# A change to a kernel

A Trainium2 kernel in raw Bass. Each change is traced through the code before it is run; then its result is given, and at the end why.

## The inputs

The reference program's inputs, by name, type and shape:

~~~text
x: float32 [4, 512, 128]
ctx_1024: float32 [4, 77, 128]
mask_SxS_bc0: bool [512, 512]
mask_BxS2_if0: int32 [4, 77]
L0_xattn_Wq: float32 [128, 128]
L0_xattn_Wk: float32 [128, 128]
L0_xattn_Wv: float32 [128, 128]
L0_xattn_hist_W: float32 [128, 256]
L0_xattn_hist_b: float32 [256]
L0_xattn_hist_ln_g: float32 [256]
L0_xattn_hist_ln_b: float32 [256]
L0_xattn_ctx_W1: float32 [256, 64]
L0_xattn_ctx_b1: float32 [64]
L0_xattn_ctx_W2: float32 [64, 1]
L0_xattn_ctx_b2: float32 [1]
L0_xattn_kg_W1: float32 [256, 128]
L0_xattn_kg_b1: float32 [128]
L0_xattn_kg_ln_g: float32 [128]
L0_xattn_kg_ln_b: float32 [128]
L0_xattn_kg_W2: float32 [128, 144]
L0_xattn_kg_b2: float32 [144]
L0_xattn_proj_W: float32 [128, 128]
L0_xattn_proj_b: float32 [128]
L0_ffn_Wfc_s: float32 [128, 512]
L0_ffn_bfc_s: float32 [512]
L0_ffn_Wproj_s: float32 [512, 128]
L0_ffn_bproj_s: float32 [128]
L0_ffn_Wr: float32 [128, 8]
L0_ffn_Wfc: float32 [8, 128, 512]
L0_ffn_bfc: float32 [8, 512]
L0_ffn_Wproj: float32 [8, 512, 128]
L0_ffn_bproj: float32 [8, 128]
L1_xattn_Wk: float32 [128, 128]
L1_xattn_bk: float32 [128]
L1_xattn_Wv: float32 [128, 128]
L1_xattn_bv: float32 [128]
L1_xattn_Wq: float32 [128, 128]
L1_xattn_bq: float32 [128]
L1_xattn_Woff: float32 [80, 128]
L1_xattn_boff: float32 [80]
L1_xattn_Wo: float32 [128, 128]
L1_xattn_bo: float32 [128]
L1_ffn_gate_w: float32 [8, 128]
L1_ffn_expert_bias: float32 [8]
L1_ffn_w1: float32 [8, 128, 352]
L1_ffn_w2: float32 [8, 352, 128]
L1_ffn_w3: float32 [8, 128, 352]
L2_xattn_wq: float32 [128, 128]
L2_xattn_wk: float32 [128, 128]
L2_xattn_wv: float32 [128, 128]
L2_xattn_wo: float32 [128, 128]
L2_ffn_W1: float32 [8, 128, 512]
L2_ffn_b1: float32 [8, 512]
L2_ffn_W2: float32 [8, 512, 128]
L2_ffn_b2: float32 [8, 128]
L2_ffn_Wr: float32 [128, 8]
L2_ffn_br: float32 [8]
L3_xattn_W_qkv: float32 [128, 384]
L3_xattn_W_proj: float32 [128, 128]
L3_xattn_b_proj: float32 [128]
L3_ffn_w_q: float32 [128, 1024]
L3_ffn_keys: float32 [8, 32, 2, 64]
L3_ffn_w_down: float32 [8192, 128]
L3_ffn_w_up: float32 [8192, 128]
~~~

## The kernel

This version passes the check below. Parts that the changes do not touch are left out, as marked.

~~~python
from contextlib import ExitStack
import numpy as np
import concourse.bass as bass
from concourse import mybir
ALU = mybir.AluOpType
ACT = mybir.ActivationFunctionType
F32 = mybir.dt.float32
F32R = mybir.dt.float32r
BF16 = mybir.dt.bfloat16
U32 = mybir.dt.uint32
I32 = mybir.dt.int32
U8 = mybir.dt.uint8
AX_X = mybir.AxisListType.X
P = 128
B, T, D = 4, 512, 128
NT = T // P
S2 = 77
H, HD = 16, 8
EPS = 1e-5
SCALE = HD ** -0.5
NK = 5
E = 8
# ... lines 23 to 25 left out
R = 103
RT = -(-T // R)
RI = R + 2
# ... lines 29 to 31 left out
PKH, PKN, PKD = 8, 32, 64
class Chain:
    def __init__(self, eng, sem):
        self.eng, self.sem, self.n = eng, sem, 0
    def link(self, ins):
        self.n += 1
        ins.then_inc(self.sem, 1)
        self.eng.wait_ge(self.sem, self.n)
def build(nc, A, out, stop_after=99):
    with ExitStack() as ctx:
# ... lines 42 to 45 left out
        def sem(name):
            return ctx.enter_context(nc.semaphore(name))
# ... lines 48 to 53 left out
        iota_k = sb("iota_k", [P, PKN])
# ... lines 55 to 67 left out
        wqkv0 = sb("wqkv0", [P, 3 * D]); wp0 = sb("wp0", [P, D])
        wq0, wk0, wv0 = (wqkv0[:, i * D:i * D + D] for i in range(3))
        pb0 = sb("pb0", [P, D])
        wa = [{n: sb(f"w{n}{i}", [P, D]) for n in "qkvo"} for i in (1, 2, 3)]
        woff = sb("woff", [P, H * NK]); boff = sb("boff", [P, H * NK])
        bq1 = sb("bq1", [P, 1]); bk1 = sb("bk1", [P, 1]); bv1 = sb("bv1", [P, D])
        bo1 = sb("bo1", [P, D]); bo3 = sb("bo3", [P, D])
# ... lines 75 to 77 left out
        w1_0 = sb("w1_0", [P, E + 1, HID]); w2_0 = sb("w2_0", [P, E + 1, 4, D])
        b1_0 = sb("b1_0", [P, E + 1, 4]); bs0 = sb("bs0", [P, 1]); b2_0 = sb("b2_0", [E, D])
        w1_1 = sb("w1_1", [P, E, HID1]); w3_1 = sb("w3_1", [P, E, HID1]); w2_1 = sb("w2_1", [P, E, 3, D])
        w1_2 = sb("w1_2", [P, E, HID]); w2_2 = sb("w2_2", [P, E, 4, D])
        b1_2 = sb("b1_2", [P, E, 4]); b2_2 = sb("b2_2", [E, D])
        wcomb = sb("wcomb", [P, 2 * PKH * PKN])
# ... lines 84 to 87 left out
        is_causal = sb("is_causal", [1, 1], I32)
        x = sb("x", [P, NT, D]); xn = sb("xn", [P, NT, D])
# ... lines 90 to 99 left out
        def carve(*shape, rows=P, dt=F32):
            n = int(np.prod(shape))
            v = arena[0:rows, at[0]:at[0] + n]
            at[0] += n
            assert at[0] <= ARENA, at[0]
            if dt is not F32:
                v = v.bitcast(dt)
            names = "abcd"[:len(shape)]
            if len(shape) > 1:
                v = v.rearrange(f"p ({' '.join(names)}) -> p {' '.join(names)}",
                                **{n_: s for n_, s in zip(names, shape)})
            return v
        done = sem("done")
        ln_stats = sem("ln_stats"); ln_mean = sem("ln_mean"); ln_rstd = sem("ln_rstd")
        ln_xn = sem("ln_xn"); ln_turned = sem("ln_turned"); ln_xnT = sem("ln_xnT")
        x_new = sem("x_new")
        dve_chain = sem("dve_chain"); act_chain = sem("act_chain"); pool_chain = sem("pool_chain")
        x_in = sem("x_in"); x_out = sem("x_out"); batch_in = sem("batch_in")
        loop_sems = [ln_stats, ln_mean, ln_rstd, ln_xn, ln_turned, ln_xnT, x_new, dve_chain,
                     act_chain, pool_chain, x_in, x_out, batch_in]
        def lsem(name):
            s = sem(name)
            loop_sems.append(s)
            return s
        W = {k: sem("w_" + k) for k in ("attn0", "misc", "ffn0", "ffn1", "ffn2", "last", "kgen", "keep", "p3")}
# ... lines 125 to 130 left out
        ctx_sb = carve(B, D, rows=S2)
        histw = carve(2 * D)
        histb = carve(2 * D, rows=S2); histg = carve(2 * D, rows=S2); histlb = carve(2 * D, rows=S2)
        cw1 = carve(2, 64); cb1 = carve(64, rows=S2); cw2 = carve(64, rows=S2); cb2 = carve(1, rows=S2)
        kw1 = carve(2, D); kb1 = carve(D, rows=B); kg = carve(D, rows=B); kb = carve(D, rows=B)
        kw2 = carve(H * 9); kb2 = carve(H * 9, rows=B)
        eh = carve(B, 2 * D, rows=S2); ehT = carve(B, 2, S2)
# ... lines 138 to 140 left out
        kh = carve(D, rows=B); khT = carve(B); kst = carve(6, rows=B); kmv = carve(2, rows=B)
        krs = carve(1, rows=B); kp = carve(H, 9, rows=B); kmx = carve(H, rows=B)
        wqt = carve(8, D); keyd = carve(8, 2 * PKN)
        m77 = carve(B, S2, dt=I32)
# ... lines 145 to 153 left out
        p_const = sem("p_const"); p_pe = sem("p_pe"); p_dve = sem("p_dve"); p_act = sem("p_act")
        p_dvec = sem("p_dvec"); p_pool = sem("p_pool"); p_poolc = sem("p_poolc")
        p_far = sem("p_far"); p_kk = sem("p_kk"); p_flag = sem("p_flag"); p_end = sem("p_end")
        with nc.Block() as block:
            @block.sync
            def _(sp):
# ... lines 160 to 162 left out
                row = lambda v, n: v.rearrange("(a n) -> a n", a=1).to_broadcast([n, v.shape[0]])
# ... lines 164 to 191 left out
                ld("misc", m77, A["mask2"].rearrange("(a b) s -> a b s", a=1).to_broadcast([P, B, S2]))
# ... lines 193 to 244 left out
            def _(pool):
# ... lines 246 to 255 left out
                for c in range(8):
                    p_, hp = c // 4, c % 4
                    for u in range(2):
                        pool.dma_start(keyd[64 * u:64 * u + 64, c, PKN * u:PKN * u + PKN],
# ... lines 260 to 277 left out
                ch.link(nc.gpsimd.iota(iota_k[:, :], [[1, PKN]], base=-PKN, channel_multiplier=0, **fl))
# ... lines 279 to 288 left out
            def _(pe):
# ... lines 290 to 323 left out
                for c in range(2):
                    mm = nc.tensor.matmul(ps[0:B, 0, 0:D], ccT[:, c, :], kw1[:, c, :], start=c == 0, stop=c == 1)
# ... lines 326 to 349 left out
            def _(dve):
# ... lines 351 to 373 left out
                nc.vector.tensor_tensor(aw1, ps[0:S2, 5, 0:B * 64].rearrange("p (b n) -> p b n", b=B),
                                        cb1.unsqueeze(1).to_broadcast([S2, B, 64]), ALU.add).then_inc(p_dve, 1)
                dve.wait_ge(p_act, 2)
                ch.link(nc.vector.tensor_tensor(aw1, aw1, cw2.unsqueeze(1).to_broadcast([S2, B, 64]), ALU.mult))
# ... lines 378 to 387 left out
                ch.link(nc.vector.tensor_tensor(kh, ps[0:B, 0, 0:D], kb1, ALU.add))
# ... lines 389 to 398 left out
                nc.vector.tensor_tensor(kp, kp, kmx.unsqueeze(2).to_broadcast([B, H, 9]), ALU.subtract)\
# ... lines 400 to 403 left out
                nc.vector.tensor_tensor(kp, kp, kmx.unsqueeze(2).to_broadcast([B, H, 9]), ALU.mult)\
# ... lines 405 to 417 left out
                for gg in range(4):
                    for dx in range(3):
                        dst = kk[:, gg * 3 + dx, :].rearrange("b (r q) -> b r q", r=4)[:, :, 0:24]
                        last = nc.vector.tensor_copy(dst.rearrange("b r (y d) -> b r y d", y=3),
                                                     kp4[:, gg, :, :, dx].unsqueeze(3).to_broadcast([B, 4, 3, HD]))
# ... lines 423 to 443 left out
            def _(act):
                act.wait_ge(p_dvec, 6 * B)
                nc.scalar.activation(eh, eh, ACT.Gelu).then_inc(p_act, 1)
                act.wait_ge(p_dve, 4)
                nc.scalar.activation(aw1, aw1, ACT.Gelu).then_inc(p_act, 1)
# ... lines 449 to 455 left out
                nc.scalar.activation(kh, kh, ACT.Gelu).then_inc(p_act, 1)
                act.wait_ge(p_pe, 9)
                nc.scalar.copy(khT, ps[:, 1, 0:B]).then_inc(p_act, 1)
                act.wait_ge(p_dve, 11)
                nc.scalar.activation(kp, kp, ACT.Exp).then_inc(p_act, 1)
        at[0] = 0
        oT = carve(T)
        qT = carve(RT * R + 2)
        kT0 = carve(T); v0 = carve(NT, D)
        qm = carve(RT * R + 2); band = carve(3, R)
        sc = carve(2, T + 2); pr = carve(2, T); pT = carve(2, 4, R)
        at_out = carve(RT, D); mx = carve(8); rs = carve(RT); rr = carve(RT)
        at[0] = T
        q3 = carve(4, T)
        kpad = carve(T + 2); kc = carve(T); km = carve(4, T)
        near = at[0]
        pt = carve(2, 1280)
        end = at[0]
        at[0] = near
        ks = carve(4, D); prod = carve(9, D); near_dots = carve(9, H); nearw = carve(2, 9, H)
        at[0] = end
        v9 = carve(NT, H, HD + 1); vm = carve(NT, D)
        e01 = carve(NT, 2, H); mA = carve(NT, H); mz = carve(NT, P)
        osb = carve(NT, H, HD + 1); den = carve(NT, H); num = carve(NT, D); tmp = carve(NT, D)
        at[0] = 0
        qTx = carve(T); kTx = carve(S2); vx = carve(D, rows=S2); kbd = carve(H, S2)
        ox = carve(D); oTx = carve(P)
        ssm = carve(2, H); srs = carve(H)
        branch = at[0]
        sx = carve(2, H, S2); aT = carve(H, P, rows=S2); smx = carve(H)
        at[0] = branch
        HG = 4
        NG = H // HG
        ofq = carve(NT, H * NK)
        hat = carve(3, HG, NK, S2)
        hsc = carve(HG, NK, S2)
        hw = carve(HG, NK, S2)
        psc = carve(H, NK); pmx = carve(H)
        aTs = carve(2, HG, P, rows=S2)
        at[0] = branch + NT * H * NK
        offs = carve(NT, H * NK); off_i = carve(NT, H * NK, dt=I32); off_t = carve(NT, H * NK)
        at[0] = 0
# ... lines 498 to 506 stand in the diff
        f = {n: lsem("f_" + n) for n in ("up", "act", "hg", "gb", "xs", "down", "y", "ysb", "yt")}
        a = {n: lsem("a_" + n) for n in ("proj", "q", "kv", "s", "sub", "exp", "p", "turn", "aT", "o", "osb",
                                         "ot", "otsb", "y", "off", "aT_even")}
        s1 = {n: lsem("s1_" + n) for n in ("ix", "pos", "abs", "hat", "sc", "used", "shift", "exp", "w", "turn", "aT", "pv",
                                           "osb", "ot", "otsb", "y")}
        k = {n: lsem("k_" + n) for n in ("sim", "idx", "dot", "act")}
        i0 = {n: lsem("i0_" + n) for n in ("qm", "s", "a", "c", "m", "p", "t", "pt", "o", "n", "mb", "turn", "oT", "y")}
        i1 = {n: lsem("i1_" + n) for n in ("nmm", "nsb", "ne", "q", "qsb", "k", "ksb", "kc", "kmr", "km", "amm", "amax",
                                           "mz", "mt", "q3m", "bmm", "exp", "pv", "osb", "e", "ee", "num", "turn")}
        bnk = lambda i: ps[:, i, :]
        HS = [(0, 6), (6, 12), (12, 16)]
        U0 = 4 * (E + 1)
        NX = (1, 2, 6, 7, 11, 12, 16, 20)[min(stop_after, 7)]
        causal = nc.values_load(is_causal[0:1, 0:1], min_val=0, max_val=1)
        with nc.Fori(0, B) as b:
            with nc.Block() as block:
                @block.sync
                def _(sp):
                    sp.dma_start(x[:, :, :], A["x"][bass.ds(b, 1)].rearrange("a (t p) d -> p (a t) d", p=P))\
                        .then_inc(x_in, 16)
                @block.gpsimd
                def _(pool):
                    ch = Chain(pool, pool_chain)
                    norm_pool(nc, pool, ch, 0, ln_mean, ln_rstd, mv, rstd, neghalf)
                @block.vector
                def _(dve):
                    nc.vector.tensor_copy(kernb[:, :], kern[:, bass.ds(b, 1), :].rearrange("p a n -> p (a n)"))
                    nc.vector.tensor_copy(ctxTb[:, :], ctxT[:, bass.ds(b, 1), :].rearrange("p a n -> p (a n)"))
                    nc.vector.tensor_copy(lenb[:, 0:1], len1[:, bass.ds(b, 1)])
                    nc.vector.tensor_copy(lenb[:, 1:2], rlen1[:, bass.ds(b, 1)])
                    dve.wait_ge(x_in, 16)
                    norm_vector(nc, dve, 0, x, xn, stats, mv, rstd, ln_stats, ln_mean, ln_rstd, ln_xn)
                @block.tensor
                def _(pe):
                    norm_tensor(nc, pe, 0, xn, ident, bnk(0), ln_xn, ln_turned)
                @block.scalar
                def _(act):
                    norm_scalar(nc, act, 0, xnT, bnk(0), ln_turned, ln_xnT)
            clear_sems(loop_sems)
            with nc.If(causal >= 1):
                with nc.Block() as block:
                    G = 4
# ... lines 549 to 700 left out
                    def _(dve):
                        ch = Chain(dve, dve_chain)
                        def keys(gg):
# ... lines 704 to 706 left out
                            w = lambda dx: wcol[:, gg * 3 + dx, bass.ds(b, 1)]
# ... lines 708 to 717 left out
                        def near_scores(t):
# ... lines 719 to 721 left out
                            for q_, k_, c in PAIRS:
                                ins = nc.vector.tensor_tensor(prod[:, n:n + c, :], ks[:, k_:k_ + c, :],
                                                              ps[:, s + q_, 0:P].unsqueeze(1).to_broadcast([P, c, D]), ALU.mult)
                                n += c
                            ch.link(ins)
# ... lines 727 to 729 left out
                            ch.link(nc.vector.tensor_tensor(p2, nearw, near_dots.unsqueeze(1).to_broadcast([P, 2, 9, H]), ALU.mult))
# ... lines 731 to 735 left out
                        def maxima(gg):
                            flat = ps[:, 0:3, :].rearrange("p b n -> p (b n)")
                            for r in range(4):
                                h_ = 4 * gg + r
                                dve.wait_ge(i1["amm"], h_ + 1)
                                for t, o in ((3, 0), (2, 512), (0, 896), (1, 1024)):
                                    ins = nc.vector.tensor_reduce(mA[:, t, h_:h_ + 1], flat[:, o:o + P * t + P], AX_X, ALU.max)
                                ins.then_inc(i1["amax"], 1)
# ... lines 744 to 766 left out
                        for j, n, dy, dx, c in NEARW:
                            ins = nc.vector.tensor_copy(nearw[:, j, n:n + c, :], kw[:, dy, dx:dx + c, :])
                        ch.link(ins)
# ... lines 770 to 783 left out
                        nc.vector.tensor_tensor(e01, e01, mA.unsqueeze(2).to_broadcast([P, NT, 2, H]), ALU.subtract)\
# ... lines 785 to 791 left out
                        wide = lambda v: v.unsqueeze(3).to_broadcast([P, NT, H, HD])
# ... lines 793 to 798 left out
            with nc.Else():
# ... lines 800 to 823 left out
                with nc.Fori(0, H) as h:
                    with nc.Block() as block:
                        @block.vector
                        def _(dve):
                            ch = Chain(dve, dve_chain)
                            nc.vector.tensor_scalar(qm, qT, headmask[:, bass.ds(h, 1)], None, ALU.mult)\
                                .then_inc(i0["qm"], 1)
                            for dx in range(3):
                                for dy in range(3):
                                    w = kernb[0:RI, bass.ds(h * 9 + (dy * 3 + dx), 1)]
# ... lines 834 to 836 left out
                                    else:
                                        ins = nc.vector.scalar_tensor_tensor(band[0:RI, dx, :], shift[0:RI, dy, 0:R], w,
                                                                             band[0:RI, dx, :], ALU.mult, ALU.add)
                                        if dy == 2:
                                            ins.then_inc(i0["qm"], 1)
                                        else:
                                            ch.link(ins)
                            def finish(t):
# ... lines 845 to 850 left out
                                nc.vector.tensor_scalar(at_out[0:R, t, bass.ds(h * HD, HD)],
# ... lines 852 to 870 left out
                        def _(pe):
# ... lines 872 to 877 left out
                            def pv(t):
# ... lines 879 to 886 left out
                                for c in range(4):
                                    mm = nc.tensor.matmul(ps[0:R, 6, t * HD:t * HD + HD], pT[:, t % 2, c, :],
                                                          v0[:, c, bass.ds(h * HD, HD)], start=c == 0, stop=c == 3)
# ... lines 890 to 908 left out
                                act.wait_ge(i0["m"], t + 1)
                                nc.scalar.activation(pr[0:R, t % 2, :], pr[0:R, t % 2, :], ACT.Exp, bias=mx[0:R, t:t + 1],
                                                     scale=SCALE, accum_out=rs[0:R, t:t + 1]).then_inc(i0["p"], 1)
                    clear_sems(loop_sems)
                with nc.Block() as block:
                    @block.tensor
                    def _(pe):
                        for t in range(RT):
                            n = min(R, T - R * t)
                            mm = nc.tensor.transpose(ps[:, 0, R * t:R * t + n], at_out[0:n, t, :], ident[0:n, 0:n])
                        mm.then_inc(i0["turn"], 1)
                    @block.scalar
                    def _(act):
                        act.wait_ge(i0["turn"], 1)
                        nc.scalar.copy(oT, bnk(0))
                clear_sems(loop_sems)
            with nc.Block() as block:
                LN = dict(x=x, xn=xn, stats=stats, mv=mv, rstd=rstd, ln_stats=ln_stats, ln_mean=ln_mean,
                          ln_rstd=ln_rstd, ln_xn=ln_xn)
                @block.sync
                def _(sp):
                    sp.wait_ge(x_new, NX)
                    sp.dma_start(out[bass.ds(b, 1)].rearrange("a (t p) d -> p (a t) d", p=P), x[:, :, :])\
                        .then_inc(x_out, 16)
                    sp.wait_ge(x_out, 16)
                @block.gpsimd
                def _(pool):
                    ch = Chain(pool, pool_chain)
                    norm = lambda n: norm_pool(nc, pool, ch, n, ln_mean, ln_rstd, mv, rstd, neghalf)
                    for n in range(min(7, stop_after)):
                        norm(n)
                        if n == 1:
                            pool.wait_ge(s1["ix"], 1)
                            for u in range(NT * NG):
                                t, hg = u // NG, u % NG
                                if u >= 3:
                                    pool.wait_ge(s1["w"], u - 2)
                                nc.gpsimd.tensor_tensor(
                                    hat[:, u % 3, :, :, :].rearrange("p h k j -> p (h k) j"),
                                    iota_j[:, :].unsqueeze(1).to_broadcast([P, HG * NK, S2]),
                                    ofq[:, t, hg * HG * NK:(hg + 1) * HG * NK].unsqueeze(2).to_broadcast([P, HG * NK, S2]),
                                    ALU.subtract).then_inc(s1["pos"], 1)
# ... lines 951 to 959 stand in the diff
                    nx = [0]
                    def norm(n):
                        if nx[0]:
                            dve.wait_ge(x_new, nx[0])
                        norm_vector(nc, dve, n, **LN)
                    def add_x(ins):
                        nx[0] += 1
                        ins.then_inc(x_new, 1)
                    def gates(n):
                        dve.wait_ge(g["log"], n + 1)
                        lg = ps[:, 7, 0:NT * E].rearrange("p (t e) -> p t e", t=NT)
                        if n == 2:
                            ch.link(nc.vector.tensor_tensor(glog[:, :, :], lg, gb[:, 1:2, :].to_broadcast([P, NT, E]), ALU.add))
                        else:
                            ch.link(nc.vector.tensor_copy(glog[:, :, :], lg))
                        ch.link(nc.vector.tensor_reduce(gs[:, :], glog[:, :, :], AX_X, ALU.max))
                        nc.vector.tensor_tensor(glog[:, :, :], glog[:, :, :], gs[:, :].unsqueeze(2).to_broadcast([P, NT, E]),
                                                ALU.subtract).then_inc(g["max"], 1)
                        dve.wait_ge(g["exp"], n + 1)
                        ch.link(nc.vector.tensor_reduce(gs[:, :], glog[:, :, :], AX_X, ALU.add))
                        ch.link(nc.vector.reciprocal(gr[:, :], gs[:, :]))
                        ch.link(nc.vector.tensor_tensor(glog[:, :, :], glog[:, :, :], gr[:, :].unsqueeze(2).to_broadcast([P, NT, E]),
                                                        ALU.mult))
                        pick = glog
                        if n == 1:
                            pick = gsel
                            ch.link(nc.vector.tensor_tensor(gsel[:, :, :], glog[:, :, :], gb[:, 0:1, :].to_broadcast([P, NT, E]),
                                                            ALU.add))
                        for t in range(NT):
                            ins = nc.vector.max(gtop[:, t, :], pick[:, t, :])
                            ins.then_inc(dve_chain, 1)
                            ch.n += 1
                        dve.wait_ge(dve_chain, ch.n)
                        for t in range(NT):
                            ins = nc.vector.max_index(gidx[:, t, :], gtop[:, t, :], pick[:, t, :])
                            ins.then_inc(dve_chain, 1)
                            ch.n += 1
                        dve.wait_ge(dve_chain, ch.n)
                        ch.link(nc.vector.tensor_copy(gidf[:, :, :], gidx[:, :, 0:2]))
                        for j in range(2):
                            ins = nc.vector.tensor_tensor(gm[:, j, :, :], iota_e[:, :].unsqueeze(1).to_broadcast([P, NT, E]),
                                                          gidf[:, :, j:j + 1].to_broadcast([P, NT, E]), ALU.is_equal)
                            ins.then_inc(dve_chain, 1)
# ... lines 1003 to 1006 left out
                        if n != 1:
# ... lines 1008 to 1010 left out
                            mul = nc.vector.tensor_tensor(gate[:, :, :], gate[:, :, :],
                                                          gr[:, :].unsqueeze(2).to_broadcast([P, NT, E]), ALU.mult)
# ... lines 1013 to 1025 left out
                    def keys_values(i):
# ... lines 1027 to 1037 left out
                        nc.vector.tensor_tensor(kbd, kTx.unsqueeze(1).to_broadcast([P, H, S2]),
                                                headmask[:, :].unsqueeze(2).to_broadcast([P, H, S2]), ALU.mult)\
                            .then_inc(a["kv"], 1)
                    def offsets():
# ... lines 1042 to 1044 left out
                        bc = lambda v: v.unsqueeze(1).to_broadcast([P, NT, H * NK])
                        ch.link(nc.vector.tensor_tensor(o3, pso, bc(boff[:, :]), ALU.add))
                        ch.link(nc.vector.tensor_tensor(o3, o3, bc(ref_k[:, :, :].rearrange("p h k -> p (h k)")), ALU.add))
                        ch.link(nc.vector.tensor_tensor(o3, o3, loc[:, :].unsqueeze(2).to_broadcast([P, NT, H * NK]), ALU.add))
# ... lines 1049 to 1061 left out
                        ch.link(nc.vector.tensor_scalar(tmp, tmp, 0.0, m, ALU.is_ge, ALU.mult))
                        ch.link(nc.vector.tensor_tensor(o3, o3, tmp, ALU.subtract))
                        ch.link(nc.vector.tensor_scalar(o3, o3, 1.0 / (S2 - 1), 2.0, ALU.mult, ALU.mult))
                        ch.link(nc.vector.tensor_scalar(o3, o3, -1.0, 1.0, ALU.add, ALU.add))
                        ch.link(nc.vector.tensor_scalar(o3, o3, float(S2), -1.0, ALU.mult, ALU.add))
                        nc.vector.tensor_scalar(o3, o3, 0.5, None, ALU.mult).then_inc(s1["ix"], 1)
                    def point_scores(u):
                        hs = slice(u % NG * HG, u % NG * HG + HG)
                        dve.wait_ge(s1["sc"], u + 1)
                        dve.wait_ge(s1["hat"], u + 1)
                        s3 = ps[:, 1 + u % NG, 0:HG * S2].rearrange("p (h s) -> p h s", h=HG)
                        nc.vector.tensor_tensor(hsc, hat[:, u % 3, :, :, :], s3.unsqueeze(2).to_broadcast([P, HG, NK, S2]),
                                                ALU.mult).then_inc(s1["used"], 1)
                        dve.wait_ge(s1["used"], u + 1)
                        if u >= NG:
                            dve.wait_ge(s1["w"], u - NG + 1)
                        ch.link(nc.vector.tensor_reduce(psc[:, hs, :], hsc, AX_X, ALU.add))
                        ch.link(nc.vector.tensor_reduce(pmx[:, hs], psc[:, hs, :], AX_X, ALU.max))
                        nc.vector.tensor_tensor(psc[:, hs, :], psc[:, hs, :], pmx[:, hs].unsqueeze(2).to_broadcast([P, HG, NK]),
                                                ALU.subtract).then_inc(s1["shift"], 1)
                    def point_weights(u):
                        hs = slice(u % NG * HG, u % NG * HG + HG)
                        dve.wait_ge(s1["exp"], u + 1)
                        ch.link(nc.vector.tensor_reduce(ssm[:, u // NG % 2, hs], psc[:, hs, :], AX_X, ALU.add))
                        if u:
                            dve.wait_ge(s1["turn"], u)
                        nc.vector.tensor_tensor(hw, hat[:, u % 3, :, :, :],
                                                psc[:, hs, :].unsqueeze(3).to_broadcast([P, HG, NK, S2]), ALU.mult)\
                            .then_inc(s1["w"], 1)
                    def sampled_out(t):
                        ch.link(nc.vector.reciprocal(srs, ssm[:, t % 2, :]))
                        dve.wait_ge(s1["pv"], (t + 1) * NG)
                        if t:
                            dve.wait_ge(s1["ot"], t)
                        nc.vector.tensor_tensor(ox.rearrange("p (h d) -> p h d", h=H),
                                                ps[:, 0, 0:P].rearrange("p (h d) -> p h d", h=H),
                                                srs.unsqueeze(2).to_broadcast([P, H, HD]), ALU.mult).then_inc(s1["osb"], 1)
                    def sampled_attention():
                        keys_values(0)
                        offsets()
                        point_scores(0)
                        for u in range(NT * NG):
# ... lines 1104 to 1110 stand in the diff
                    def soft(i, t):
                        n = NT * (i - 1) + t
                        dve.wait_ge(a["s"], n + 1)
                        for j, (h0, h1) in enumerate(HS):
                            s3 = ps[:, 2 + j, 0:(h1 - h0) * S2].rearrange("p (h s) -> p h s", s=S2)
                            ch.link(nc.vector.tensor_reduce(smx[:, h0:h1], s3, AX_X, ALU.max))
                            if j == 0 and n >= 2:
                                dve.wait_ge(a["turn"], 4 * (n - 1))
                            ins = nc.vector.tensor_tensor(sx[:, n % 2, h0:h1, :], s3, smx[:, h0:h1].unsqueeze(2)
                                                          .to_broadcast([P, h1 - h0, S2]), ALU.subtract)
                            if j == 2:
                                ins.then_inc(a["sub"], 1)
                    def attend(i, t):
                        n = NT * (i - 1) + t
                        dve.wait_ge(a["exp"], n + 1)
                        ch.link(nc.vector.tensor_reduce(ssm[:, 0, :], sx[:, n % 2, :, :], AX_X, ALU.add))
                        ch.link(nc.vector.reciprocal(srs, ssm[:, 0, :]))
                        for q in (1, 3):
                            dve.wait_ge(a["turn"], 4 * n + q + 1)
                            nc.vector.tensor_copy(aT[:, 4 * q:4 * q + 4, :], ps[0:S2, 5 + q % 2, :]
                                                  .rearrange("p (h c) -> p h c", h=4)).then_inc(a["aT"], 1)
                        dve.wait_ge(a["o"], n + 1)
                        nc.vector.tensor_tensor(ox.rearrange("p (h d) -> p h d", h=H),
                                                ps[:, 0, 0:P].rearrange("p (h d) -> p h d", h=H),
                                                srs.unsqueeze(2).to_broadcast([P, H, HD]), ALU.mult).then_inc(a["osb"], 1)
                    def attention(i):
                        keys_values(i)
                        soft(i, 0)
                        for t in range(NT):
                            if t + 1 < NT:
                                soft(i, t + 1)
# ... lines 1142 to 1180 stand in the diff
                    add_x(nc.vector.tensor_tensor(x[:, :, :], x[:, :, :], pb0[:, :].unsqueeze(1).to_broadcast([P, NT, D]), ALU.add))
                    if stop_after >= 1:
                        norm(0)
                        gates(0)
                        for u in range(4 * (E + 1)):
                            if u >= 4:
                                dve.wait_ge(f["act"], u + 1)
                                dve.wait_ge(f["gb"], u // 4)
                                nc.vector.tensor_tensor(hb[:, u % 4, :], hb[:, u % 4, :], ps[:, 5 + u // 4 % 2, :], ALU.mult)\
                                    .then_inc(f["hg"], 1)
                        add_ffn(0)
                    if stop_after >= 2:
                        norm(1)
                        sampled_attention()
                    if stop_after >= 3:
                        norm(2)
                        gates(1)
                        for e in range(E):
                            dve.wait_ge(f["gb"], E + e + 1)
                            if e >= 2:
                                dve.wait_ge(f["up"], U0 + 2 * 3 * (e - 1))
                            nc.vector.tensor_tensor(xs[:, e % 2, :], xnT, ps[:, 5 + e % 2, :], ALU.mult).then_inc(f["xs"], 1)
                            for c in range(3):
                                u = 3 * e + c
                                n = CH1[c][1]
                                dve.wait_ge(f["act"], U0 + u + 1)
                                dve.wait_ge(f["up"], U0 + 2 * u + 2)
                                nc.vector.tensor_tensor(hb[0:n, u % 4, :], hb[0:n, u % 4, :], ps[0:n, 2 + u % 2, :], ALU.mult)\
                                    .then_inc(f["hg"], 1)
                        add_ffn(1)
                    if stop_after >= 4:
                        norm(3)
                        attention(1)
                    if stop_after >= 5:
                        norm(4)
                        gates(2)
                        for u in range(4 * E):
                            dve.wait_ge(f["act"], U0 + 3 * E + u + 1)
                            dve.wait_ge(f["gb"], 2 * E + u // 4 + 1)
                            nc.vector.tensor_tensor(hb[:, u % 4, :], hb[:, u % 4, :], ps[:, 5 + u // 4 % 2, :], ALU.mult)\
                                .then_inc(f["hg"], 1)
                        add_ffn(2)
# ... lines 1223 to 1228 left out
                    assert nx[0] == NX, nx[0]
                @block.tensor
                def _(pe):
                    def norm(n):
                        norm_tensor(nc, pe, n, xn, ident, bnk(0), ln_xn, ln_turned)
# ... lines 1234 to 1244 left out
                    def gate_rows(n, e):
# ... lines 1246 to 1251 left out
                        for t in range(NT):
                            mm = nc.tensor.transpose(ps[:, 5 + e % 2 if n else 5 + (e + 1) % 2, t * P:t * P + P],
                                                     gate[:, t, e:e + 1].to_broadcast([P, P]), ident[:, :])
# ... lines 1255 to 1283 left out
                    def sampled_attention():
# ... lines 1285 to 1291 left out
                        def scores(u):
                            t, hg = u // NG, u % NG
                            if t:
                                pe.wait_ge(s1["used"], u - NG + 1)
# ... lines 1296 to 1309 left out
                        def values(u):
                            t, hg = u // NG, u % NG
# ... lines 1312 to 1326 left out
                        for u in range(NG):
                            scores(u)
                        for u in range(NT * NG):
                            t, hg = u // NG, u % NG
                            turned(u)
                            if t + 1 < NT:
                                scores(u + NG)
# ... lines 1334 to 1339 left out
                        values(NT * NG - 1)
# ... lines 1341 to 1458 left out
                    if stop_after >= 7:
                        norm(6)
                        for t in range(NT):
                            if t >= 2:
                                pe.wait_ge(k["idx"], t - 1)
# ... lines 1464 to 1466 left out
                def _(act):
# ... lines 1468 to 1480 left out
                    def sampled_attention():
# ... lines 1482 to 1502 left out
                        for u in range(NT * NG):
                            hs = slice(u % NG * HG, u % NG * HG + HG)
                            act.wait_ge(s1["shift"], u + 1)
                            nc.scalar.activation(psc[:, hs, :], psc[:, hs, :], ACT.Exp).then_inc(s1["exp"], 1)
                            if u + 2 < NT * NG:
# ... lines 1508 to 1510 left out
                            if u >= NG and u % NG == 2:
                                out_in(u // NG - 1)
                        weights_in(NT * NG - 1)
# ... lines 1514 to 1536 left out
                            if t:
                                out_in(t - 1)
                        out_in(NT - 1)
                    if stop_after >= 1:
                        norm(0)
                        gates(0)
                        act.wait_ge(W["ffn0"], wcount["ffn0"])
                        for u in range(4 * (E + 1)):
                            act.wait_ge(f["up"], u + 1)
                            if u >= 4:
                                act.wait_ge(f["down"], u - 3)
                            nc.scalar.activation(hb[:, u % 4, :], bnk(1 + u % 3), ACT.Gelu_apprx_tanh,
                                                 bias=b1_0[:, u // 4, u % 4:u % 4 + 1]).then_inc(f["act"], 1)
                        ffn_out(0, bs0[:, :])
                    if stop_after >= 2:
                        norm(1)
                        sampled_attention()
                    if stop_after >= 3:
                        norm(2)
                        gates(1)
                        for u in range(3 * E):
                            n = CH1[u % 3][1]
                            act.wait_ge(f["up"], U0 + 2 * u + 1)
                            if u >= 4:
                                act.wait_ge(f["down"], U0 + u - 3)
                            nc.scalar.activation(hb[0:n, u % 4, :], ps[0:n, u % 2, :], ACT.Silu).then_inc(f["act"], 1)
                        ffn_out(1, None)
                    if stop_after >= 4:
                        norm(3)
                        attention(1)
                    if stop_after >= 5:
                        norm(4)
                        gates(2)
                        for u in range(4 * E):
                            act.wait_ge(f["up"], U0 + 6 * E + u + 1)
                            if u >= 4:
                                act.wait_ge(f["down"], U0 + 3 * E + u - 3)
                            nc.scalar.activation(hb[:, u % 4, :], bnk(1 + u % 3), ACT.Relu,
                                                 bias=b1_2[:, u // 4, u % 4:u % 4 + 1]).then_inc(f["act"], 1)
                        ffn_out(2, None)
                    if stop_after >= 6:
                        norm(5)
                        attention(2)
# ... lines 1580 to 1587 stand in the diff
        nc.vector.bn_stats(stats[:, t, :], x[:, t, :]).then_inc(ln_stats, 1)
    dve.wait_ge(ln_stats, NT * (n + 1))
    for t in range(NT):
        nc.vector.bn_aggr(mv[:, t, :], stats[:, t, :]).then_inc(ln_mean, 1)
    dve.wait_ge(ln_mean, NT * (n + 1))
    dve.wait_ge(ln_rstd, n + 1)
    for t in range(NT):
        nc.vector.tensor_scalar(xn[:, t, :], x[:, t, :], mv[:, t, 0:1], rstd[:, t:t + 1],
                                ALU.subtract, ALU.mult).then_inc(ln_xn, 1)
def norm_pool(nc, pool, ch, n, ln_mean, ln_rstd, mv, rstd, neghalf):
    pool.wait_ge(ln_mean, NT * (n + 1))
    ch.link(nc.gpsimd.tensor_scalar(rstd[:, :], mv[:, :, 1], EPS, None, ALU.add))
    nc.gpsimd.tensor_tensor(rstd[:, :], rstd[:, :], neghalf[:, 0:NT], ALU.pow).then_inc(ln_rstd, 1)
def norm_tensor(nc, pe, n, xn, ident, bank, ln_xn, ln_turned):
    for t in range(NT):
        pe.wait_ge(ln_xn, NT * n + t + 1)
        mm = nc.tensor.transpose(bank[:, t * P:t * P + P], xn[:, t, :], ident[:, :])
    mm.then_inc(ln_turned, 1)
def norm_scalar(nc, act, n, xnT, bank, ln_turned, ln_xnT):
    act.wait_ge(ln_turned, n + 1)
    nc.scalar.copy(xnT, bank).then_inc(ln_xnT, 1)
def kernel(**inputs):
    import numpy as _np
    import concourse.bacc as _bacc
    from concourse import mybir as _mybir
    from concourse.bass_utils import run_bass_kernel_spmd as _run
    a = {k: _np.asarray(v) for k, v in inputs.items()}
    c = _np.ascontiguousarray
    def cols(v):
        return v.reshape(v.shape[0], -1, P).transpose(2, 0, 1)
    L0, F0, L1, F1, L2, F2, L3, F3 = ("L0_xattn_", "L0_ffn_", "L1_xattn_", "L1_ffn_", "L2_xattn_", "L2_ffn_",
                                      "L3_xattn_", "L3_ffn_")
    arrays = {
        "x": a["x"], "ctx_1024": a["ctx_1024"], "mask": a["mask_SxS_bc0"], "mask2": a["mask_BxS2_if0"],
        "Wq0": a[L0 + "Wq"], "Wk0": a[L0 + "Wk"], "Wv0": a[L0 + "Wv"], "Wp0": a[L0 + "proj_W"], "bp0": a[L0 + "proj_b"],
        "hist_W": a[L0 + "hist_W"], "hist_b": a[L0 + "hist_b"], "hist_ln_g": a[L0 + "hist_ln_g"],
        "hist_ln_b": a[L0 + "hist_ln_b"], "ctx_W1": a[L0 + "ctx_W1"], "ctx_b1": a[L0 + "ctx_b1"],
        "ctx_W2": a[L0 + "ctx_W2"].reshape(-1), "ctx_b2": a[L0 + "ctx_b2"], "kg_W1": a[L0 + "kg_W1"],
        "kg_b1": a[L0 + "kg_b1"], "kg_ln_g": a[L0 + "kg_ln_g"], "kg_ln_b": a[L0 + "kg_ln_b"],
        "kg_W2": a[L0 + "kg_W2"], "kg_b2": a[L0 + "kg_b2"],
        "Wfc_s": a[F0 + "Wfc_s"], "Wproj_s": a[F0 + "Wproj_s"], "bproj_s": a[F0 + "bproj_s"],
        "Wr0": a[F0 + "Wr"], "Wfc": a[F0 + "Wfc"], "bfc": cols(_np.concatenate([a[F0 + "bfc_s"][None], a[F0 + "bfc"]])), "Wproj": a[F0 + "Wproj"], "bproj": a[F0 + "bproj"],
        "wq1": a[L1 + "Wq"].T, "wk1": a[L1 + "Wk"].T, "wv1": a[L1 + "Wv"].T, "wo1": a[L1 + "Wo"].T,
# ... lines 1631 to 1635 left out
        "wq3": a[L3 + "W_qkv"][:, 0:D], "wk3": a[L3 + "W_qkv"][:, D:2 * D], "wv3": a[L3 + "W_qkv"][:, 2 * D:],
# ... lines 1637 to 1639 left out
        "w_ud": _np.concatenate([a[F3 + "w_down"], a[F3 + "w_up"]], axis=1),
    }
    nc = _bacc.Bacc("TRN2", target_bir_lowering=False, num_devices=1)
    feed, A = {}, {}
# ... lines 1644 to 1646 left out
        A[name] = nc.dram_tensor(f"in_{name}", v.shape, _mybir.dt.from_np(v.dtype), kind="ExternalInput").ap()
    out = nc.dram_tensor("out", (B, T, D), _mybir.dt.float32, kind="ExternalOutput").ap()
    build(nc, A, out, STOP)
    return _run(nc, [feed], core_ids=[0]).results[0]["out"]
~~~

## The check

Each version is built for the chip and then run in the instruction-level simulator with its race detector on. The run must end, and the outputs must be finite and agree with the reference within bounds. A version can fail by a data race, a semaphore race, a deadlock, NaN or inf, wrong values, a read of memory that it has not written, or a refusal by the build. The simulator fills memory that was never written with NaN and refuses most reads of bytes that still belong to an earlier tile.

## Change 1, to the kernel above

~~~diff
--- before.py
+++ after.py
@@ -498,9 +498,9 @@
         hb = carve(4, T); xs = carve(2, T); yT = carve(T)
         at[0] = 0
         sims = carve(16, PKN); eqk = carve(16, PKN); kmax = carve(16); kidx = carve(16)
-        eid = carve(8); eidi = carve(8, dt=I32); esc = carve(8); dots = carve(8); hv = carve(8)
-        rows_g = carve(PKH, 2 * D); junk = carve(D); accu = carve(D)
-        rows_in = sem("rows_in")
+        eid = carve(PKH); eidi = carve(NT, PKH, dt=I32); esc = carve(NT, PKH); dots = carve(2, PKH); hv = carve(2, PKH)
+        rows_g = carve(NT, PKH, 2 * D); junk = carve(PKH, D)
+        rows_in = [sem(f"rows_in{t}") for t in range(NT)]
         b_ready = lsem("b_ready")
         q0_mm = lsem("q0_mm"); q0_sb = lsem("q0_sb")
         g = {n: lsem("g_" + n) for n in ("log", "max", "exp", "done", "turn", "gT")}
@@ -951,9 +951,9 @@
                     for t in range(NT if stop_after >= 7 else 0):
                         pool.wait_ge(k["idx"], t + 1)
                         for h in range(PKH):
-                            pool.indirect_dma_start(out=rows_g[:, h, :], out_offset=None, in_=A["w_ud"],
-                                                    in_offset=bass.IndirectOffsetOnAxis(ap=eidi[:, h:h + 1], axis=0))\
-                                .then_inc(rows_in, 16)
+                            pool.indirect_dma_start(out=rows_g[:, t, h, :], out_offset=None, in_=A["w_ud"],
+                                                    in_offset=bass.IndirectOffsetOnAxis(ap=eidi[:, t, h:h + 1], axis=0))\
+                                .then_inc(rows_in[t], 16)
                 @block.vector
                 def _(dve):
                     ch = Chain(dve, dve_chain)
@@ -1104,7 +1104,7 @@
                             if u + 1 < NT * NG:
                                 point_scores(u + 1)
                             point_weights(u)
-                            if u >= NG and u % NG == 0:
+                            if u >= NG and u % NG == 1:
                                 sampled_out(u // NG - 1)
                         sampled_out(NT - 1)
                         project_rows(s1["y"], NT, bo1)
@@ -1142,39 +1142,45 @@
                             attend(i, t)
                         project_rows(a["y"], NT * i, bo3 if i == 2 else None)
                     def product_keys():
+                        bc = lambda v: v.unsqueeze(2).to_broadcast([P, 16, PKN])
                         for t in range(NT):
                             dve.wait_ge(k["sim"], t + 1)
                             s3 = ps[:, t % 2, :].rearrange("p (c n) -> p c n", c=16)
-                            bc = lambda v: v.unsqueeze(2).to_broadcast([P, 16, PKN])
                             ch.link(nc.vector.tensor_reduce(kmax, s3, AX_X, ALU.max))
                             ch.link(nc.vector.tensor_tensor(eqk, s3, bc(kmax), ALU.is_ge))
                             ch.link(nc.vector.tensor_tensor(eqk, eqk, iota_k[:, :].unsqueeze(1).to_broadcast([P, 16, PKN]),
                                                             ALU.mult))
                             ch.link(nc.vector.tensor_reduce(kidx, eqk, AX_X, ALU.min))
-                            ch.link(nc.vector.tensor_scalar(eid, kidx[:, 0:8], float(PKN), float(PKN * PKN + PKN), ALU.mult,
+                            ch.link(nc.vector.tensor_scalar(eid, kidx[:, 0:PKH], float(PKN), float(PKN * PKN + PKN), ALU.mult,
                                                             ALU.add))
-                            ch.link(nc.vector.tensor_tensor(eid, eid, kidx[:, 8:16], ALU.add))
-                            nc.vector.tensor_copy(eidi, eid).then_inc(k["idx"], 1)
-                            ch.link(nc.vector.tensor_tensor(esc, kmax[:, 0:8], kmax[:, 8:16], ALU.add))
-                            ch.link(nc.vector.tensor_scalar(esc, esc, 0.0, None, ALU.max))
-                            dve.wait_ge(rows_in, b * (16 * PKH * NT) + 16 * PKH * (t + 1))
+                            ch.link(nc.vector.tensor_tensor(eid, eid, kidx[:, PKH:2 * PKH], ALU.add))
+                            nc.vector.tensor_copy(eidi[:, t, :], eid).then_inc(k["idx"], 1)
+                            dve.wait_ge(k["idx"], t + 1)
+                            ch.link(nc.vector.tensor_tensor(esc[:, t, :], kmax[:, 0:PKH], kmax[:, PKH:2 * PKH], ALU.add))
+                            ch.link(nc.vector.tensor_scalar(esc[:, t, :], esc[:, t, :], 0.0, None, ALU.max))
+                        def hidden(t):
+                            dve.wait_ge(rows_in[t], b * (16 * PKH) + 16 * PKH)
+                            if t:
+                                dve.wait_ge(k["dot"], PKH * t)
                             for h in range(PKH):
-                                ins = nc.vector.tensor_tensor_reduce(junk, rows_g[:, h, 0:D], xn[:, t, :], 1.0, 0.0, ALU.mult,
-                                                                     ALU.add, dots[:, h:h + 1])
-                                if h < PKH - 1:
-                                    ch.link(ins)
-                                else:
-                                    ins.then_inc(k["dot"], 1)
+                                nc.vector.tensor_tensor_reduce(junk[:, h, :], rows_g[:, t, h, 0:D], xn[:, t, :], 1.0, 0.0,
+                                                               ALU.mult, ALU.add, dots[:, t % 2, h:h + 1])\
+                                    .then_inc(k["dot"], 1)
+                        def up_rows(t):
                             dve.wait_ge(k["act"], t + 1)
-                            ch.link(nc.vector.tensor_tensor(hv, hv, esc, ALU.mult))
+                            ch.link(nc.vector.tensor_tensor(hv[:, t % 2, :], hv[:, t % 2, :], esc[:, t, :], ALU.mult))
                             for h in range(PKH):
-                                ins = nc.vector.scalar_tensor_tensor(x[:, t, :], rows_g[:, h, D:2 * D], hv[:, h:h + 1],
+                                ins = nc.vector.scalar_tensor_tensor(x[:, t, :], rows_g[:, t, h, D:2 * D], hv[:, t % 2, h:h + 1],
                                                                      x[:, t, :], ALU.mult, ALU.add)
                                 if h < PKH - 1:
                                     ch.link(ins)
                                 else:
                                     add_x(ins)
-                                    dve.wait_ge(x_new, nx[0])
+                        for t in range(NT):
+                            hidden(t)
+                            if t:
+                                up_rows(t - 1)
+                        up_rows(NT - 1)
                     dve.wait_ge(i0["y"], 1)
                     y = bnk(1).rearrange("p (t d) -> p t d", t=NT)
                     ch.link(nc.vector.tensor_tensor(x[:, :, :], x[:, :, :], y, ALU.add))
@@ -1580,8 +1586,8 @@
                     if stop_after >= 7:
                         norm(6)
                         for t in range(NT):
-                            act.wait_ge(k["dot"], t + 1)
-                            nc.scalar.activation(hv, dots, ACT.Gelu).then_inc(k["act"], 1)
+                            act.wait_ge(k["dot"], PKH * (t + 1))
+                            nc.scalar.activation(hv[:, t % 2, :], dots[:, t % 2, :], ACT.Gelu).then_inc(k["act"], 1)
             clear_sems(loop_sems)
 def norm_vector(nc, dve, n, x, xn, stats, mv, rstd, ln_stats, ln_mean, ln_rstd, ln_xn):
     for t in range(NT):
~~~

### Trace

1. Hunks in order.
 - Carves: `eid` [8], `eidi`/`esc` [4,8], `dots`/`hv` [2,8], `rows_g` [4,8,256], `junk` [8,128]; `accu` goes; `rows_in` becomes four semaphores.
 - Pool gathers: write `rows_g[:, t, h, :]`, read `eidi[:, t, h:h+1]`, increment `rows_in[t]`.
 - `sampled_attention` on the Vector queue: `sampled_out(u // NG - 1)` moves from `u % NG == 0` to `== 1`.
 - `product_keys`: split into an index loop, `hidden(t)` and `up_rows(t)`; `k["dot"]` counts 8 per t; the `x_new` wait after `add_x` goes.
 - ACT: waits `PKH * (t + 1)` and uses halves `t % 2` of `dots` and `hv`.

2. Space. The sum in floats is 512+512+16+16+8+32+32+16+16 = 1160 before `rows_g`, then 8192 reaches 9352, and `junk` 1024 reaches 10376. The causal layout starts at 512 and runs 2048+514+512+2048 to 5634, `pt` to 8194, then 576+512+128+64+512+576+64+512+512 to 11650. That layout passes `assert at[0] <= ARENA`, so ARENA is at least 11650 and 10376 fits. The printed semaphores come to about 130 with the three new ones, against the 256 on the core, of which some are reserved.

3. Does the wider `rows_g` (1160 to 9352) land on live bytes? The attention(2) layout holds `kbd`, `ox`, `oTx`, `sx`, `aT` up to about 6781. Each gather waits `pool.wait_ge(k["idx"], t + 1)`. That increment follows `dve.wait_ge(k["sim"], t + 1)`, and the vector queue reached it after `norm(6)`, whose `dve.wait_ge(x_new, nx[0])` covers the last projection, whose matmuls read `oTx` and come after the reads of `sx` and `aT`. The old tenants are finished. `xnT`, read by the similarity matmuls, is declared in omitted lines; it is used alongside `hb` and `qTx` at offset 0, and no printed carve names it.

4. Index loop. At t=0 the ops on `kmax`, `eqk`, `kidx` and `eid` are linked, the copy to `eidi[:, 0, :]` takes `k["idx"]` to 1, and `dve.wait_ge(k["idx"], t + 1)` keeps `eid` safe from t=1. `esc[:, t, :]` reads `kmax` under a link before the next reduce. At t=2 the PE line `pe.wait_ge(k["idx"], t - 1)` needs 1, given after every read of bank 0 for t=0. At t=3 it needs 2. No wait there depends on `rows_in`, so the loop runs through.

5. Gathers. All 32 may now be outstanding, each with its own index column and destination. Are 32 too many for the software descriptor rings? The Trainium skill's hang page warns of overflowing the 16 KiB per partition carveout. 32 x 128 rows is 4096 descriptors a side at 16 bytes, 64 KiB, while 16 partitions of 16 KiB hold 256 KiB. It fits.
 Eight gathers add 128 to `rows_in[t]`; the wait is `b * (16 * PKH) + 16 * PKH`: 128 at b=0, 512 at b=3. The semaphores are plain `sem`, outside `loop_sems`, so they accumulate as the formula expects. The wait is for the full total, so partial increments of sharing DMAs cannot satisfy it early.

6. Hidden dots. The order on the vector queue is hidden 0, hidden 1, up 0, hidden 2, up 1, hidden 3, up 2, up 3. Within one call the eight ops write separate `junk[:, h, :]` and dot columns. hidden(1) waits `k["dot"]` 8 before reusing `junk`; hidden(3) waits 24. hidden(2) overwrites `dots[:, 0, :]`: up_rows(0) has passed `dve.wait_ge(k["act"], 1)`, so ACT has read them. hidden(3) stands after act 2 likewise. `xn` was written in norm(6), and `k["sim"]` lies behind PE's waits on `ln_xn`.

7. Can ACT at t=2 overwrite `hv[:, 0, :]` while up_rows(0) still reads it? ACT waits for `k["dot"]` 24, supplied by hidden(2), issued behind the last `scalar_tensor_tensor` of up_rows(0). That last op is not waited for explicitly. The Trainium skill says the Vector queue is strict FIFO; its stale-read warning concerns a consumer on the same engine taking the producer's output, while here the hazard is a read completing before eight later ops do. In addition, `add_x(ins)` and the dot increments are on one engine, in order. The ACT write cannot overtake that read.

8. Dropped `x_new` wait. The next op touches `x[:, t+1, :]`, a different slice, and hidden reads `xn`, not `x`. The store waits `sp.wait_ge(x_new, NX)` with NX 20; add_x is still called four times, so `assert nx[0] == NX` holds.
 up_rows itself links the `hv` multiply before the columns serve as scalars, and links h 0 to 6 on `x[:, t, :]`.

9. sampled_out. NG = 4. Old order at u=4: point_scores(5), point_weights(4), sampled_out(0). New at u=5: point_scores(6), point_weights(5), sampled_out(0). Could this deadlock? point_scores(6) needs `sc` 7 (scores(6) issued in PE trip 2) and `hat` 7 (ACT trip 4). point_weights(5) needs `exp` 6, which follows `shift` 6 from point_scores(5), and `turn` 5 from turned(4), first in PE trip 4. None of the printed ones needs `osb`. ACT's `out_in` comes at `u % NG == 2`, trip 6, after `exp` 6. At u=13 the picture repeats; the last call stands after the loop.

10. Does `ssm[:, t % 2, hs]` survive? point_weights(5) writes half 1; half 0 is rewritten at u=8, after sampled_out(0). `ox` reuse keeps `dve.wait_ge(s1["ot"], t)`.
 Bank 0 is the open place: sampled_out(0) reads it, and PE's values(4) writes it for t=1. Formerly `w` 6 came after sampled_out(0), so a PE wait on `w` alone would have covered it; now `w` 6 does not, while a wait on `osb` does. The `values` lines are omitted, so what they wait for is not visible. `s1["osb"]` is a separate semaphore incremented by the reading op; no printed line shows a missing wait.

11. ACT operands and leftovers: `dots[:, t % 2, :]` is [128,8], legal. No printed line uses `accu`, and `bc` was only hoisted inside its function.

12. Weighing. No fault is found in the printed lines. The riskiest new access is ACT's write of `hv[:, 0, :]` at t=2, closed by `act.wait_ge(k["dot"], PKH * (t + 1))` behind up_rows(0) on an in-order queue. The residual doubt is bank 0 between sampled_out and the omitted `values`, a data race if it exists. The forecast is a pass.

Verdict before the run: it passes the check (chance of passing: 84 in 100).

### Result

The version passed the check.

## Why change 1 passed

A near version failed with a semaphore race:

~~~text
SemaphoreRace: DVE (I-4027) waits for semaphore $134 rows_in >= 128, which can be met by Pool (I-2807) (incremented it to 16), Pool (I-2810) (incremented it to 32), Pool (I-2813) (incremented it to 48), Pool (I-2816) (incremented it to 64), Pool (I-2819) (incremented it to 80), Pool (I-2822) (incremented it to 96), Pool (I-2825) (incremented it to 112), Pool (I-2828) (incremented it to 128) and also by Pool (I-2860) (incremented it to 288), Pool (I-2863) (incremented it to 304), Pool (I-2866) (incremented it to 320), Pool (I-2869) (incremented it to 336), Pool (I-2872) (incremented it to 352), Pool (I-2875) (incremented it to 368), Pool (I-2878) (incremented it to 384), Pool (I-2882) (increm [cut]
~~~

From that version to this one:

~~~diff
--- before.py
+++ after.py
@@ -501,5 +501,5 @@
         eid = carve(PKH); eidi = carve(NT, PKH, dt=I32); esc = carve(NT, PKH); dots = carve(2, PKH); hv = carve(2, PKH)
         rows_g = carve(NT, PKH, 2 * D); junk = carve(PKH, D)
-        rows_in = sem("rows_in")
+        rows_in = [sem(f"rows_in{t}") for t in range(NT)]
         b_ready = lsem("b_ready")
         q0_mm = lsem("q0_mm"); q0_sb = lsem("q0_sb")
@@ -954,5 +954,5 @@
                             pool.indirect_dma_start(out=rows_g[:, t, h, :], out_offset=None, in_=A["w_ud"],
                                                     in_offset=bass.IndirectOffsetOnAxis(ap=eidi[:, t, h:h + 1], axis=0))\
-                                .then_inc(rows_in, 16)
+                                .then_inc(rows_in[t], 16)
                 @block.vector
                 def _(dve):
@@ -1160,5 +1160,5 @@
                             ch.link(nc.vector.tensor_scalar(esc[:, t, :], esc[:, t, :], 0.0, None, ALU.max))
                         def hidden(t):
-                            dve.wait_ge(rows_in, b * (16 * PKH * NT) + 16 * PKH * (t + 1))
+                            dve.wait_ge(rows_in[t], b * (16 * PKH) + 16 * PKH)
                             if t:
                                 dve.wait_ge(k["dot"], PKH * t)
~~~

The place most easily broken is the wait before `hidden(t)` reads `rows_g[:, t, h, 0:D]`. The index loop now raises `k["idx"]` for all four tiles before any `hidden` call, so 32 gathers may be outstanding at once. In this version `.then_inc(rows_in[t], 16)` gives each tile its own count. Only eight gathers raise it per pass of `b`, by 128, and `b * (16 * PKH) + 16 * PKH` asks for the whole of it: 128 at b=0, 512 at b=3.

The near version differs only in the one `rows_in` semaphore. Its message says that the wait for `rows_in >= 128` can be met by I-2807 to I-2828, the steps 16 to 128, and also by I-2860 and later, which reach 288 and more. Those values exceed 256, so they belong to gathers of a tile after the second. The fault it reports is that increments of a later tile, ordered neither after the wait nor after the increments it counts, can meet that wait. The Trainium skill's DMA page gives the hardware ground: DMAs in flight on one semaphore can fill the count before an earlier one has landed, so each in-flight slot needs its own. A chip was not run.

The kernel before the change also shared `rows_in`. There `dve.wait_ge(rows_in, ...)` for tile t preceded the copy that raised `k["idx"]` for tile t+1, so the next gathers could not start.

The trace in hindsight. The forecast was right. Step 5 decided it: eight gathers add 128 to `rows_in[t]`, and the wait is for that full total. The recount agrees: 1160, 9352 and 10376 floats; 11650 for the causal layout; 6781 for the attention layout; waits of 128 and 512.

Step 9 took the `hat`, `turn` and `scores` order partly from left-out lines. Step 10 left the bank 0 wait in `values` open; the pass settles it for the simulator, as it does step 7's `hv` reuse. Step 12 ranked `hv` as the riskiest access, though the near version broke at `rows_in`.

To carry over. When a change lets DMAs for several tiles be outstanding together, check whether their completion waits share one semaphore that a later tile's gathers can raise without being ordered after the wait or after the increments it counts. A wait that formerly held back the next tile's issue may have been what made sharing safe.
